# A change to a kernel

A Trainium2 kernel in Tile for eight cores. Each change is traced through the code before it is run; then its result is given, and at the end why.

## The inputs

From the reference program:

~~~python
kernel_name = 'mk_audio_tower_d1_tok_aud1d512_r4_9e9fda'
~~~

The reference program's inputs, by name, type and shape, before any split over the cores:

~~~text
x: bfloat16 [64, 5000]
L0_tok_weight: bfloat16 [16, 5000, 128]
L0_tok_bias: bfloat16 [16, 128]
L0_tok_mask: bfloat16 [5000, 128]
L0_ffn_gate_w: bfloat16 [8, 128]
L0_ffn_gate_b: bfloat16 [8]
L0_ffn_sw1: bfloat16 [2, 512, 128]
L0_ffn_sb1: bfloat16 [2, 512]
L0_ffn_sw2: bfloat16 [2, 128, 512]
L0_ffn_sb2: bfloat16 [2, 128]
L0_ffn_rw1: bfloat16 [8, 512, 128]
L0_ffn_rb1: bfloat16 [8, 512]
L0_ffn_rw2: bfloat16 [8, 128, 512]
L0_ffn_rb2: bfloat16 [8, 128]
~~~

## The kernel

This version passes the check below.

~~~python
import ml_dtypes
import numpy as np
from concourse import mybir
from concourse.masks import make_identity
from concourse.libnrt import PhysicalAddress, get_dma_mask_from_physical, logical_to_physical_core_id
BF = mybir.dt.bfloat16
F32 = mybir.dt.float32
U32 = mybir.dt.uint32
ALU = mybir.AluOpType
ACTF = mybir.ActivationFunctionType
ENG = mybir.EngineType
AX = mybir.AxisListType
GROUPS = [list(range(8))]
NG = 625
PG, JG = 125, 5
PM = 112
BIG = 1e30
SUBS = ((0, 2), (2, 2), (4, 2), (6, 2), (8, 2), (10, 2), (12, 2), (14, 1), (15, 1))
NP = 4
def input_shard_spec():
    g = ("core_a", "core_b", "hbm")
    q = ("core_b", "hbm")
    return {
        "x": (None, g),
        "L0_tok_weight": (None, g, None),
        "L0_tok_mask": (g, None),
        "L0_ffn_rw1": ("core_a", q, None),
        "L0_ffn_rw2": ("core_a", None, q),
        "L0_ffn_sw1": ("core_a", q, None),
        "L0_ffn_sw2": ("core_a", None, q),
        "L0_ffn_rb1": ("core_a", q),
        "L0_ffn_sb1": ("core_a", q),
    }
def _consts():
    a = np.zeros((128, 288), np.float32)
    p = np.arange(128)[:, None]
    q = np.arange(32)[None, :]
    a[:, 0:32] = np.where((p % 32) // 16 == q // 16, 0.0, BIG)
    a[:, 32:160] = np.eye(128) - 1.0 / 128
    for h in range(2):
        for i in range(64):
            a[2 * i + h, 160 + 64 * h + i] = 1.0
    b = np.zeros((128, 143 + 16), np.float32)
    for h in range(2):
        for r in range(8):
            for i in range(8):
                b[h * 64 + r * 8 + i, 15 + 2 * h + 16 * i] = 1.0
                b[h * 64 + r * 8 + i, 143 + 2 * i + h] = 1.0
    c = np.zeros((16, 128), np.float32)
    for e in range(16):
        c[e, e:128:16] = 1.0
    return [m.astype(ml_dtypes.bfloat16) for m in (a, b, c)]
def kernel(tc, ins, outs):
    nc = tc.nc
    out = outs[0]
    x_d, w_d, m_d = ins["x"], ins["L0_tok_weight"], ins["L0_tok_mask"]
    ca_d, cb_d, cc_d = [nc.inline_tensor(m, name=f"kconst{i}") for i, m in enumerate(_consts())]
    with (
        tc.sbuf_pool(name="sb", bufs=1) as sb,
        tc.psum_pool(name="ps", bufs=1) as ps,
        tc.manual_schedule(engines={ENG.PE, ENG.Activation, ENG.DVE, ENG.SP, ENG.Pool}),
    ):
        def st(shape, dt, name):
            return sb.tile(shape, dt, name=name)
        def pt(shape, dt, name, tag):
            return ps.tile(shape, dt, name=name, tag=tag, bufs=1)
        ca = st([128, 288], BF, "ca")
        cb = st([128, 159], BF, "cb")
        cc_ = st([16, 128], BF, "cc_")
        idt = st([128, 128], BF, "idt")
        ident = idt[:]
        bigm = ca[:, 0:32]
        cent = ca[:, 32:160]
        x_s = st([64, NG], BF, "x_s")
        mask = st([PG, JG * 128], BF, "mask")
        wt = st([PG, 16, JG * 128], BF, "wt")
        wm = [st([PG, n, JG * 128], BF, f"wm{i}") for i, (_, n) in enumerate(SUBS)]
        part = [st([64, 256], BF, f"part{i}") for i in range(8)]
        got = [st([128, 256], BF, f"got{i}") for i in range(NP)]
        fin = st([64, 8, 2, 128], BF, "fin")
        zer = st([128, 512], BF, "zer")
        perm = st([128, 128], F32, "perm")
        xT = st([PG, JG, 64], BF, "xT")
        w1n = st([128, 5, 128], BF, "w1n")
        w2n = st([64, 5, 2, 128], BF, "w2n")
        w1c = st([128, 5, 128], BF, "w1c")
        wsh = st([128, 5, 2, 128], BF, "wsh")
        wall = [st([128, 8, 2, 128], BF, f"wall{k}") for k in range(5)]
        tokb = st([16, 128], BF, "tokb")
        b1n = st([5, 128], BF, "b1n")
        b2s = st([128, 128], BF, "b2s")
        gw = st([8, 128], BF, "gw")
        gwc = st([8, 128], BF, "gwc")
        gb = st([8, 1], BF, "gb")
        gwT = st([128, 8], BF, "gwT")
        wT = st([128, 128], BF, "wT")
        t = st([128, 128], BF, "t")
        eps = st([128, 1], F32, "eps")
        iota = st([128, 8], F32, "iota")
        cwe = st([128, 128], BF, "cwe")
        nc.vector.memset(zer[:], 0.0)
        make_identity(nc, idt[:])
        nc.vector.memset(eps[:], 1e-5)
        nc.vector.memset(fin[:], 0.0)
        junk = st([128, 1], F32, "junk")
        nc.scalar.activation(junk[:], eps[:], ACTF.Sqrt)
        wt1 = pt([128, 512], F32, "wps", "W")
        def warm(wps, n, cols=512):
            for _ in range(n):
                nc.tensor.matmul(wps[:, 0:cols], zer[:, 0:128], zer[:, 0:cols], start=True, stop=True)
        with tc.collective(
            replica_groups=GROUPS,
            shared_outs=[g[:] for g in got] + [w[:] for w in wall] + [fin[:]],
            sems=NP + 6,
        ) as cc:
            nc.sync.dma_start(out=mask[0:PM, :], in_=m_d[0 : PM * JG, :].rearrange("(p j) d -> p (j d)", j=JG))
            nc.scalar.dma_start(out=x_s[:], in_=x_d[:, :])
            nc.sync.dma_start(
                out=wt[PM:PG, :, :], in_=w_d[:, PM * JG : NG, :].rearrange("e (p j) d -> p e (j d)", j=JG)
            )
            nc.scalar.dma_start(
                out=mask[PM:PG, :], in_=m_d[PM * JG : NG, :].rearrange("(p j) d -> p (j d)", j=JG)
            )
            for e0, n in SUBS:
                nc.sync.dma_start(
                    out=wt[0:PM, e0 : e0 + n, :],
                    in_=w_d[e0 : e0 + n, 0 : PM * JG, :].rearrange("e (p j) d -> p e (j d)", j=JG),
                )
            nc.sync.dma_start(out=cb[:], in_=cb_d[:, :])
            nc.sync.dma_start(out=cc_[:], in_=cc_d[:, :])
            nc.sync.dma_start(
                out=w2n[:, 0:4, :, :], in_=ins["L0_ffn_rw2"].rearrange("e (p h) f -> p e h f", h=2)
            )
            nc.sync.dma_start(
                out=w2n[:, 4:5, :, :], in_=ins["L0_ffn_sw2"].rearrange("e (p h) f -> p e h f", h=2)
            )
            nc.sync.dma_start(out=w1n[:, 0:4, :], in_=ins["L0_ffn_rw1"].rearrange("e f d -> f e d"))
            nc.sync.dma_start(out=w1n[:, 4:5, :], in_=ins["L0_ffn_sw1"].rearrange("e f d -> f e d"))
            nc.sync.dma_start(out=ca[:], in_=ca_d[:, :])
            nc.gpsimd.dma_start(out=tokb[:], in_=ins["L0_tok_bias"][:, :])
            nc.gpsimd.dma_start(out=gw[:], in_=ins["L0_ffn_gate_w"][:, :])
            nc.gpsimd.dma_start(out=gb[:], in_=ins["L0_ffn_gate_b"][:].rearrange("(e a) -> e a", a=1))
            nc.gpsimd.dma_start(out=b1n[0:4, :], in_=ins["L0_ffn_rb1"][:, :])
            nc.gpsimd.dma_start(out=b1n[4:5, :], in_=ins["L0_ffn_sb1"][:, :])
            nc.gpsimd.memset(wT[:], 0.0)
            nc.gpsimd.memset(t[:, 127:128], 1.0)
            nc.gpsimd.memset(cwe[:], 0.0)
            nc.gpsimd.memset(cwe[:, 8:10], 1.0)
            nc.gpsimd.memset(b2s[:], 0.0)
            nc.sync.dma_start(out=b2s[0:8, :], in_=ins["L0_ffn_rb2"][:, :])
            nc.sync.dma_start(out=b2s[8:10, :], in_=ins["L0_ffn_sb2"][:, :])
            nc.gpsimd.iota(
                iota[:], pattern=[[1, 8]], base=0, channel_multiplier=0, allow_small_or_imprecise_dtypes=True
            )
            warm(wt1, 6)
            xps = pt([PG, JG, 64], BF, "xps", "A2")
            for j in range(JG):
                nc.tensor.transpose(xps[:, j, :], x_s[:, j : NG : JG], idt[0:64, 0:64])
            nc.scalar.copy(xT[:], xps[:])
            warm(wt1, 4)
            incs = {}
            for i, (e0, n) in enumerate(SUBS):
                g, hf = e0 // 4, (e0 % 4) // 2
                off = (e0 % 2) * 128
                nc.vector.tensor_tensor(
                    out=wm[i][:],
                    in0=wt[:, e0 : e0 + n, :],
                    in1=mask[:].unsqueeze(1).to_broadcast([PG, n, JG * 128]),
                    op=ALU.mult,
                )
                po = pt([64, n * 128], F32, f"po{i}", f"A{i % 3}")
                for j in range(JG):
                    nc.tensor.matmul(
                        po[:], xT[:, j, :], wm[i][:, :, j * 128 : (j + 1) * 128],
                        start=(j == 0), stop=(j == JG - 1),
                    )
                pp = part[2 * g + hf]
                nc.scalar.copy(pp[:, off : off + n * 128], po[:])
                if (e0 + n) % 2 == 0:
                    incs[2 * g + hf] = cc.remote_dma_broadcast_einops(
                        got[g][64 * hf : 64 * hf + 64, :], pp[:], remote_sem=cc.sems[g],
                        rearrange="R (S b) f -> S (R b) f", sizes=dict(S=8, b=8),
                    )
            h_ps = pt([128, 128], F32, "h_ps", "B")
            hT_ps = pt([128, 128], F32, "hT_ps", "W")
            nc.tensor.matmul(h_ps[:], cc_[:], tokb[:], start=True, stop=False)
            nc.tensor.matmul(hT_ps[:], tokb[:], cc_[:], start=True, stop=True)
            hT_v = hT_ps[:].rearrange("d (b e) -> d b e", e=16)
            def consume(i):
                cc.wait_inc(cc.sems[i], incs[2 * i] + incs[2 * i + 1], acquire=[got[i][:]])
                for k in range(2):
                    e = 4 * i + k
                    g = got[i][:, k * 128 : (k + 1) * 128]
                    nc.tensor.matmul(
                        hT_v[:, :, e : e + 3 : 2], g, cb[:, 143:159].rearrange("p (b h) -> p b h", h=2),
                        start=False, stop=True, skip_group_check=True,
                    )
                    nc.tensor.matmul(h_ps[:], cb[:, 15 - e : 143 - e], g, start=False, stop=(e == 13))
            nc.vector.tensor_scalar(
                out=gwc[:, 0:127], in0=gw[:, 0:127], scalar1=gw[:, 127:128], scalar2=None, op0=ALU.subtract
            )
            nc.vector.tensor_copy(gwc[:, 127:128], gb[:])
            gp = pt([128, 16], BF, "gp", "A1")
            nc.tensor.transpose(gp[:, 8:13], b1n[:], idt[0:5, 0:5])
            nc.tensor.transpose(gp[:, 0:8], gwc[:], idt[0:8, 0:8])
            nc.vector.tensor_tensor(
                out=w1c[:, :, 0:127], in0=w1n[:, :, 0:127],
                in1=w1n[:, :, 127:128].to_broadcast([128, 5, 127]), op=ALU.subtract,
            )
            nc.vector.tensor_copy(w1c[:, :, 127:128], gp[:, 8:13].unsqueeze(2))
            nc.vector.tensor_copy(gwT[:], gp[:, 0:8])
            wp2 = pt([128, 5, 128], BF, "wp2", "A1")
            for k in range(5):
                for hf in range(2):
                    nc.tensor.transpose(wp2[:, k, 64 * hf : 64 * hf + 64], w2n[:, k, hf, :], idt[0:64, 0:64])
            nc.scalar.copy(
                wsh[:, :, 1, :].rearrange("f e (p h) -> f e h p", h=2),
                wp2[:].rearrange("f e (h p) -> f e h p", h=2),
            )
            consume(0)
            consume(1)
            consume(2)
            consume(3)
            wp1 = pt([128, 5, 128], BF, "wp1", "A0")
            for k in range(5):
                nc.tensor.transpose(wp1[:, k, :], w1c[:, k, :], ident)
            bs1 = st([128, 6], F32, "bs1")
            mv1 = st([128, 2], F32, "mv1")
            hT = st([128, 128], BF, "hT")
            nc.scalar.copy(hT[:], hT_ps[:])
            nc.vector.bn_stats(out=bs1[:], in_=h_ps[:])
            nc.vector.bn_aggr(out=mv1[:], in_=bs1[:])
            nc.vector.tensor_copy(wsh[:, :, 0, :], wp1[:])
            h = st([128, 128], F32, "h")
            nc.scalar.copy(h[:], h_ps[:])
            pq = st([128, 2], F32, "pq")
            nc.scalar.activation(pq[:, 0:1], mv1[:, 1:2], ACTF.Sqrt, bias=eps[:])
            nc.scalar.activation(pq[:, 1:2], mv1[:, 1:2], ACTF.Sqrt, scale=128.0)
            wt2 = pt([128, 512], F32, "wt2", "W")
            hC_ps = pt([128, 128], F32, "hC_ps", "A2")
            nc.tensor.matmul(hC_ps[:], cent, hT[:], start=True, stop=True)
            warm(wt2, 1)
            hC = st([128, 128], BF, "hC")
            nc.vector.tensor_copy(hC[:], hC_ps[:])
            for k in range(5):
                incs[NP + k] = cc.remote_dma_broadcast_einops(
                    wall[k][:].rearrange("p r a d -> p r (a d)"), wsh[:, k, :, :].rearrange("p a d -> p (a d)"),
                    remote_sem=cc.sems[NP + k], repeat="R p f -> S p R f",
                )
            G = pt([128, 32], F32, "G", "A1")
            for g in range(4):
                sl = slice(32 * g, 32 * g + 32)
                nc.tensor.matmul(G[sl, :], hC[:, sl], hC[:, sl], start=True, stop=True, tile_position=(0, 32 * g))
            warm(wt2, 6)
            warm(wt2, 2, 128)
            nc.vector.scalar_tensor_tensor(
                out=pq[:, 1:2], in0=pq[:, 0:1], scalar=1e-12, in1=pq[:, 1:2], op0=ALU.mult, op1=ALU.add
            )
            rq = st([128, 2], F32, "rq")
            nc.vector.reciprocal(out=rq[:], in_=pq[:])
            rrow = st([128, 32], F32, "rrow")
            nc.vector.transpose(out=rrow[:], in_=rq[:, 1:2].to_broadcast([128, 32]))
            P = st([128, 32], F32, "P")
            nc.vector.scalar_tensor_tensor(
                out=P[:], in0=G[:], scalar=rq[:, 1:2], in1=rrow[:], op0=ALU.mult, op1=ALU.mult
            )
            s2 = st([128, 32], F32, "s2")
            nc.vector.scalar_tensor_tensor(
                out=s2[:], in0=P[:], scalar=-1.0, in1=P[:], op0=ALU.mult, op1=ALU.mult
            )
            ns = st([128, 32], F32, "ns")
            nmx = st([128, 1], F32, "nmx")
            nc.vector.tensor_tensor_reduce(
                out=ns[:], in0=bigm, in1=s2[:], scale=1.0, scalar=3e38, op0=ALU.add, op1=ALU.min,
                accum_out=nmx[:],
            )
            ew = st([128, 32], BF, "ew")
            rs = st([128, 1], F32, "rs")
            nc.scalar.activation(ew[:], ns[:], ACTF.Exp, bias=nmx[:], scale=-1.0, accum_out=rs[:])
            xl = st([128, 128], BF, "xl")
            nc.vector.tensor_scalar(
                out=xl[:], in0=h[:], scalar1=mv1[:, 0:1], scalar2=rq[:, 0:1], op0=ALU.subtract, op1=ALU.mult
            )
            for g in range(4):
                sl = slice(32 * g, 32 * g + 32)
                nc.vector.transpose(out=wT[sl, sl], in_=ew[sl, :])
            rr = st([128, 1], F32, "rr")
            nc.vector.reciprocal(out=rr[:], in_=rs[:])
            c_ps = pt([128, 128], F32, "c_ps", "A2")
            nc.tensor.matmul(c_ps[:], wT[:], xl[:], start=True, stop=True)
            warm(wt2, 6)
            nc.vector.tensor_copy(perm[:], ca[:, 160:288])
            h2 = st([128, 128], F32, "h2")
            nc.vector.scalar_tensor_tensor(
                out=h2[:], in0=c_ps[:], scalar=rr[:], in1=h[:], op0=ALU.mult, op1=ALU.add
            )
            bs2 = st([128, 6], F32, "bs2")
            mv2 = st([128, 2], F32, "mv2")
            nc.vector.bn_stats(out=bs2[:], in_=h2[:])
            nc.vector.bn_aggr(out=mv2[:], in_=bs2[:])
            hc = st([128, 128], BF, "hc")
            nc.vector.tensor_scalar(
                out=hc[:, 0:127], in0=h2[:, 0:127], scalar1=mv2[:, 0:1], scalar2=None, op0=ALU.subtract
            )
            sd = st([128, 1], F32, "sd")
            nc.scalar.activation(sd[:], mv2[:, 1:2], ACTF.Sqrt, bias=eps[:])
            nc.scalar.activation(junk[:], eps[:], ACTF.Gelu)
            r2 = st([128, 1], F32, "r2")
            nc.vector.reciprocal(out=r2[:], in_=sd[:])
            nc.vector.tensor_scalar(
                out=t[:, 0:127], in0=hc[:, 0:127], scalar1=r2[:], scalar2=None, op0=ALU.mult
            )
            tT_ps = pt([128, 128], BF, "tT_ps", "B")
            nc.tensor.transpose(tT_ps[:], t[:], ident)
            tT = st([128, 128], BF, "tT")
            nc.vector.tensor_copy(
                tT[:].rearrange("d (h p) -> d h p", h=2), tT_ps[:].rearrange("d (p h) -> d h p", h=2)
            )
            lg_ps = pt([128, 8], F32, "lg_ps", "B")
            nc.tensor.matmul(lg_ps[:], tT[:], gwT[:], start=True, stop=True)
            top = st([128, 8], F32, "top")
            idx = st([128, 8], U32, "idx")
            idf = st([128, 2], F32, "idf")
            hm = st([128, 1], F32, "hm")
            th = st([128, 8], F32, "th")
            sel0 = st([128, 8], F32, "sel0")
            sel1 = st([128, 8], F32, "sel1")
            d1 = st([128, 8], F32, "d1")
            pe = st([128, 8], F32, "pe")
            se = st([128, 1], F32, "se")
            cw = st([128, 8], F32, "cw")
            def gate_a():
                nc.vector.max(out=top[:], in_=lg_ps[:])
                nc.vector.tensor_scalar(out=hm[:], in0=top[:, 0:1], scalar1=-0.5, scalar2=None, op0=ALU.mult)
                nc.vector.max_index(out=idx[:], in_max=top[:], in_values=lg_ps[:])
                nc.vector.tensor_copy(idf[:], idx[:, 0:2])
            def gate_b():
                nc.vector.tensor_scalar(
                    out=sel0[:], in0=iota[:], scalar1=idf[:, 0:1], scalar2=None, op0=ALU.is_equal
                )
                nc.vector.tensor_scalar(out=d1[:], in0=th[:], scalar1=-1.0, scalar2=1.0, op0=ALU.mult, op1=ALU.add)
                nc.vector.tensor_scalar(
                    out=sel1[:], in0=iota[:], scalar1=idf[:, 1:2], scalar2=None, op0=ALU.is_equal
                )
                nc.vector.reciprocal(out=d1[:], in_=d1[:])
                nc.vector.tensor_tensor(out=sel0[:], in0=sel0[:], in1=sel1[:], op=ALU.add)
                nc.vector.tensor_scalar(
                    out=pe[:], in0=d1[:], scalar1=-0.5, scalar2=None, op0=ALU.add, op1=ALU.add, accum_out=se[:]
                )
                nc.vector.reciprocal(out=se[:], in_=se[:])
                for dst in (cwe[:, 0:8], cw[:]):
                    nc.vector.scalar_tensor_tensor(
                        out=dst, in0=pe[:], scalar=se[:], in1=sel0[:], op0=ALU.mult, op1=ALU.mult
                    )
            gate_a()
            acc = [st([128, 128], F32, f"acc{a}") for a in range(2)]
            res = st([128, 128], BF, "res")
            hgs = {}
            def mm1(k):
                cc.wait_inc(cc.sems[NP + k], incs[NP + k], acquire=[wall[k][:]])
                hp = pt([128, 8, 128], F32, f"hp{k}", f"A{k % 3}")
                for r in range(8):
                    nc.tensor.matmul(hp[:, r, :], wall[k][:, r, 0, :], tT[:], start=True, stop=True)
                hg = sb.tile([128, 8, 128], BF, name="hg", tag="hg", bufs=5)
                if k == 0:
                    nc.scalar.activation(th[:], lg_ps[:], ACTF.Tanh, bias=hm[:], scale=0.5)
                nc.scalar.activation(hg[:], hp[:], ACTF.Gelu)
                hgs[k] = hg
            os_ = {}
            def mm2(k, pe_only=False, dve_only=False):
                hg = hgs[k]
                if k < 4:
                    if not dve_only:
                        o = os_[k] = pt([128, 2, 128], F32, f"o{k}", "BW"[k % 2])
                        for a in range(2):
                            for c in range(4):
                                nc.tensor.matmul(
                                    o[:, a, :], hg[:, 4 * a + c, :], wall[k][:, 4 * a + c, 1, :],
                                    start=(c == 0), stop=(c == 3),
                                )
                    if pe_only:
                        return
                    o = os_[k]
                    for a in range(2):
                        e = 4 * a + k
                        if (k, a) == (0, 1):
                            nc.vector.tensor_scalar(
                                out=acc[1][:], in0=o[:, a, :], scalar1=cw[:, e : e + 1], scalar2=None, op0=ALU.mult
                            )
                        else:
                            nc.vector.scalar_tensor_tensor(
                                out=acc[a][:], in0=o[:, a, :], scalar=cw[:, e : e + 1], in1=acc[a][:],
                                op0=ALU.mult, op1=ALU.add,
                            )
                    if k == 3:
                        nc.vector.tensor_tensor(out=acc[0][:], in0=acc[0][:], in1=acc[1][:], op=ALU.add)
                else:
                    for r in range(8):
                        nc.tensor.matmul(osh[:], hg[:, r, :], wall[k][:, r, 1, :], start=False, stop=(r == 7))
                    nc.vector.tensor_tensor(out=res[:], in0=osh[:], in1=acc[0][:], op=ALU.add)
            mm1(0)
            mm1(1)
            mm1(2)
            oh = pt([128, 128], F32, "oh", "W")
            nc.tensor.matmul(oh[:], perm[:], h2[:], start=True, stop=True)
            gate_b()
            nc.vector.tensor_copy(acc[0][:], oh[:])
            cT = st([128, 128], BF, "cT")
            mm2(0, pe_only=True)
            cT_ps = pt([128, 128], BF, "cT_ps", "W")
            nc.tensor.transpose(cT_ps[:], cwe[:], ident)
            nc.vector.tensor_copy(cT[:], cT_ps[:])
            mm2(0, dve_only=True)
            mm1(3)
            mm2(1)
            mm1(4)
            osh = pt([128, 128], F32, "osh", "A2")
            nc.tensor.matmul(osh[:], cT[:], b2s[:], start=True, stop=False)
            mm2(2)
            mm2(3)
            mm2(4)
            for arm in tc.SwitchCoreId([ENG.Pool], n=256):
                rank = arm.logical % 8
                node = arm.node_id_4
                if rank:
                    dst = PhysicalAddress.from_phys(
                        logical_to_physical_core_id(arm.logical - rank, node), node_id=node
                    )
                    mask_ = get_dma_mask_from_physical(arm.pa.phys, dst.phys)
                    for hf in range(2):
                        cc.remote_dma(
                            fin[:, rank, hf, :], res[64 * hf : 64 * hf + 64, :], remote_sem=cc.sems[NP + 5],
                            pid=dst.pnc, routing_id=dst.rid, dma_engine_mask=mask_,
                        )
                else:
                    tot = 0
                    for r in range(1, 8):
                        s = logical_to_physical_core_id(arm.logical + r, node)
                        tot += bin(get_dma_mask_from_physical(s, arm.pa.phys)).count("1")
                    cc.wait_inc(cc.sems[NP + 5], 2 * tot, acquire=[fin[:]])
        outv = out[:, :, :].flatten().rearrange("(r p h d) -> p r h d", r=8, p=64, h=2)
        for hf in range(2):
            nc.sync.dma_start(out=outv[:, 0, hf, :], in_=res[64 * hf : 64 * hf + 64, :])
        nc.scalar.dma_start(
            out=outv[:, 1:8, :, :].rearrange("p r h d -> p r (h d)"),
            in_=fin[:, 1:8, :, :].rearrange("p r h d -> p r (h d)"),
        )
~~~

## The check

Each version is built for the chip and then run in the instruction-level simulator with its race detector on. The run must end, and the outputs must be finite and agree with the reference within bounds. A version can fail by a data race, a semaphore race, a deadlock, NaN or inf, wrong values, a read of memory that it has not written, or a refusal by the build. The simulator fills memory that was never written with NaN and refuses most reads of bytes that still belong to an earlier tile. Tile gives a tile its slot at its first write; tiles of one tag take their slots in the order in which the code first writes them, while other ready work may be reordered; a deadlock over slots is found when the kernel is built.

## Change 1, to the kernel above

~~~diff
--- before.py
+++ after.py
@@ -15,7 +15,7 @@
 PG, JG = 125, 5
 PM = 112
 BIG = 1e30
-SUBS = ((0, 2), (2, 2), (4, 2), (6, 2), (8, 2), (10, 2), (12, 2), (14, 1), (15, 1))
+SUBS = ((0, 2), (2, 2), (4, 2), (6, 2), (8, 2), (10, 2), (12, 1), (13, 1), (14, 1), (15, 1))
 NP = 4
 def input_shard_spec():
     g = ("core_a", "core_b", "hbm")
@@ -84,16 +84,17 @@
         w1n = st([128, 5, 128], BF, "w1n")
         w2n = st([64, 5, 2, 128], BF, "w2n")
         w1c = st([128, 5, 128], BF, "w1c")
-        wsh = st([128, 5, 2, 128], BF, "wsh")
+        w2a = st([128, 2, 128], BF, "w2a")
+        w1a = st([128, 2, 128], BF, "w1a")
+        wsh = st([128, 3, 2, 128], BF, "wsh")
         wall = [st([128, 8, 2, 128], BF, f"wall{k}") for k in range(5)]
         tokb = st([16, 128], BF, "tokb")
-        b1n = st([5, 128], BF, "b1n")
         b2s = st([128, 128], BF, "b2s")
         gw = st([8, 128], BF, "gw")
         gwc = st([8, 128], BF, "gwc")
-        gb = st([8, 1], BF, "gb")
         gwT = st([128, 8], BF, "gwT")
-        wT = st([128, 128], BF, "wT")
+        wT = st([128, 32], BF, "wT")
+        tT = st([128, 128], BF, "tT")
         t = st([128, 128], BF, "t")
         eps = st([128, 1], F32, "eps")
         iota = st([128, 8], F32, "iota")
@@ -103,7 +104,7 @@
         nc.vector.memset(eps[:], 1e-5)
         nc.vector.memset(fin[:], 0.0)
         junk = st([128, 1], F32, "junk")
-        nc.scalar.activation(junk[:], eps[:], ACTF.Sqrt)
+        nc.scalar.activation(junk[:], eps[:], ACTF.Exp)
         wt1 = pt([128, 512], F32, "wps", "W")
         def warm(wps, n, cols=512):
             for _ in range(n):
@@ -122,10 +123,11 @@
                 out=mask[PM:PG, :], in_=m_d[PM * JG : NG, :].rearrange("(p j) d -> p (j d)", j=JG)
             )
             for e0, n in SUBS:
-                nc.sync.dma_start(
-                    out=wt[0:PM, e0 : e0 + n, :],
-                    in_=w_d[e0 : e0 + n, 0 : PM * JG, :].rearrange("e (p j) d -> p e (j d)", j=JG),
-                )
+                for c0, c1 in ((0, 384), (384, 640)) if e0 == 15 else ((0, 640),):
+                    nc.sync.dma_start(
+                        out=wt[0:PM, e0 : e0 + n, c0:c1],
+                        in_=w_d[e0 : e0 + n, 0 : PM * JG, :].rearrange("e (p j) d -> p e (j d)", j=JG)[:, :, c0:c1],
+                    )
             nc.sync.dma_start(out=cb[:], in_=cb_d[:, :])
             nc.sync.dma_start(out=cc_[:], in_=cc_d[:, :])
             nc.sync.dma_start(
@@ -139,11 +141,16 @@
             nc.sync.dma_start(out=ca[:], in_=ca_d[:, :])
             nc.gpsimd.dma_start(out=tokb[:], in_=ins["L0_tok_bias"][:, :])
             nc.gpsimd.dma_start(out=gw[:], in_=ins["L0_ffn_gate_w"][:, :])
-            nc.gpsimd.dma_start(out=gb[:], in_=ins["L0_ffn_gate_b"][:].rearrange("(e a) -> e a", a=1))
-            nc.gpsimd.dma_start(out=b1n[0:4, :], in_=ins["L0_ffn_rb1"][:, :])
-            nc.gpsimd.dma_start(out=b1n[4:5, :], in_=ins["L0_ffn_sb1"][:, :])
-            nc.gpsimd.memset(wT[:], 0.0)
-            nc.gpsimd.memset(t[:, 127:128], 1.0)
+            nc.gpsimd.dma_start(
+                out=gwT[127:128, :], in_=ins["L0_ffn_gate_b"][:].rearrange("(a e) -> a e", a=1)
+            )
+            rb1 = ins["L0_ffn_rb1"].rearrange("(a e) f -> a e f", a=1)
+            nc.gpsimd.dma_start(out=w1a[127:128, :, :], in_=rb1[:, 0:2, :])
+            nc.gpsimd.dma_start(out=wsh[127:128, 0:2, 0, :], in_=rb1[:, 2:4, :])
+            nc.gpsimd.dma_start(
+                out=wsh[127:128, 2:3, 0, :], in_=ins["L0_ffn_sb1"].rearrange("(a e) f -> a e f", a=1)
+            )
+            nc.gpsimd.memset(tT[:], 1.0)
             nc.gpsimd.memset(cwe[:], 0.0)
             nc.gpsimd.memset(cwe[:, 8:10], 1.0)
             nc.gpsimd.memset(b2s[:], 0.0)
@@ -152,7 +159,7 @@
             nc.gpsimd.iota(
                 iota[:], pattern=[[1, 8]], base=0, channel_multiplier=0, allow_small_or_imprecise_dtypes=True
             )
-            warm(wt1, 6)
+            warm(wt1, 7)
             xps = pt([PG, JG, 64], BF, "xps", "A2")
             for j in range(JG):
                 nc.tensor.transpose(xps[:, j, :], x_s[:, j : NG : JG], idt[0:64, 0:64])
@@ -162,12 +169,13 @@
             for i, (e0, n) in enumerate(SUBS):
                 g, hf = e0 // 4, (e0 % 4) // 2
                 off = (e0 % 2) * 128
-                nc.vector.tensor_tensor(
-                    out=wm[i][:],
-                    in0=wt[:, e0 : e0 + n, :],
-                    in1=mask[:].unsqueeze(1).to_broadcast([PG, n, JG * 128]),
-                    op=ALU.mult,
-                )
+                for c0, c1 in ((0, 384), (384, 640)) if e0 == 15 else ((0, 640),):
+                    nc.vector.tensor_tensor(
+                        out=wm[i][:, :, c0:c1],
+                        in0=wt[:, e0 : e0 + n, c0:c1],
+                        in1=mask[:, c0:c1].unsqueeze(1).to_broadcast([PG, n, c1 - c0]),
+                        op=ALU.mult,
+                    )
                 po = pt([64, n * 128], F32, f"po{i}", f"A{i % 3}")
                 for j in range(JG):
                     nc.tensor.matmul(
@@ -197,27 +205,31 @@
                     )
                     nc.tensor.matmul(h_ps[:], cb[:, 15 - e : 143 - e], g, start=False, stop=(e == 13))
             nc.vector.tensor_scalar(
-                out=gwc[:, 0:127], in0=gw[:, 0:127], scalar1=gw[:, 127:128], scalar2=None, op0=ALU.subtract
-            )
-            nc.vector.tensor_copy(gwc[:, 127:128], gb[:])
-            gp = pt([128, 16], BF, "gp", "A1")
-            nc.tensor.transpose(gp[:, 8:13], b1n[:], idt[0:5, 0:5])
-            nc.tensor.transpose(gp[:, 0:8], gwc[:], idt[0:8, 0:8])
-            nc.vector.tensor_tensor(
-                out=w1c[:, :, 0:127], in0=w1n[:, :, 0:127],
-                in1=w1n[:, :, 127:128].to_broadcast([128, 5, 127]), op=ALU.subtract,
-            )
-            nc.vector.tensor_copy(w1c[:, :, 127:128], gp[:, 8:13].unsqueeze(2))
-            nc.vector.tensor_copy(gwT[:], gp[:, 0:8])
-            wp2 = pt([128, 5, 128], BF, "wp2", "A1")
+                out=gwc[:], in0=gw[:], scalar1=gw[:, 127:128], scalar2=None, op0=ALU.subtract
+            )
+            gp = pt([128, 8], BF, "gp", "A1")
+            nc.tensor.transpose(gp[:], gwc[:], idt[0:8, 0:8])
+            nc.vector.tensor_copy(gwT[0:127, :], gp[0:127, :])
+            for k in range(5):
+                nc.vector.tensor_scalar(
+                    out=w1c[:, k, :], in0=w1n[:, k, :], scalar1=w1n[:, k, 127:128], scalar2=None, op0=ALU.subtract
+                )
+            consume(0)
+            wp2 = pt([128, 5, 128], BF, "wp2", "A2")
             for k in range(5):
                 for hf in range(2):
                     nc.tensor.transpose(wp2[:, k, 64 * hf : 64 * hf + 64], w2n[:, k, hf, :], idt[0:64, 0:64])
-            nc.scalar.copy(
-                wsh[:, :, 1, :].rearrange("f e (p h) -> f e h p", h=2),
-                wp2[:].rearrange("f e (h p) -> f e h p", h=2),
-            )
-            consume(0)
+            for dst, k0, k1 in ((w2a[:], 0, 2), (wsh[:, :, 1, :], 2, 5)):
+                nc.scalar.copy(
+                    dst.rearrange("f e (p h) -> f e h p", h=2),
+                    wp2[:, k0:k1, :].rearrange("f e (h p) -> f e h p", h=2),
+                )
+            def share(k, src):
+                incs[NP + k] = cc.remote_dma_broadcast_einops(
+                    wall[k][:].rearrange("p r a d -> p r (a d)"), src.rearrange("p a d -> p (a d)"),
+                    remote_sem=cc.sems[NP + k], repeat="R p f -> S p R f",
+                )
+            share(0, w2a[:])
             consume(1)
             consume(2)
             consume(3)
@@ -230,65 +242,73 @@
             nc.scalar.copy(hT[:], hT_ps[:])
             nc.vector.bn_stats(out=bs1[:], in_=h_ps[:])
             nc.vector.bn_aggr(out=mv1[:], in_=bs1[:])
-            nc.vector.tensor_copy(wsh[:, :, 0, :], wp1[:])
-            h = st([128, 128], F32, "h")
-            nc.scalar.copy(h[:], h_ps[:])
             pq = st([128, 2], F32, "pq")
-            nc.scalar.activation(pq[:, 0:1], mv1[:, 1:2], ACTF.Sqrt, bias=eps[:])
-            nc.scalar.activation(pq[:, 1:2], mv1[:, 1:2], ACTF.Sqrt, scale=128.0)
+            den = st([128, 1], F32, "den")
+            rln = st([128, 1], F32, "rln")
+            rn = st([128, 1], F32, "rn")
+            rn2 = st([128, 1], F32, "rn2")
+            nc.gpsimd.tensor_scalar(
+                out=pq[:, 0:1], in0=mv1[:, 1:2], scalar1=1e-5, scalar2=0.5, op0=ALU.add, op1=ALU.pow
+            )
+            nc.gpsimd.tensor_scalar(
+                out=pq[:, 1:2], in0=mv1[:, 1:2], scalar1=128.0, scalar2=0.5, op0=ALU.mult, op1=ALU.pow
+            )
+            nc.gpsimd.scalar_tensor_tensor(
+                out=den[:], in0=pq[:, 0:1], scalar=1e-12, in1=pq[:, 1:2], op0=ALU.mult, op1=ALU.add
+            )
+            nc.gpsimd.tensor_scalar(out=rn[:], in0=den[:], scalar1=-1.0, scalar2=None, op0=ALU.pow)
+            nc.gpsimd.tensor_scalar(out=rn2[:], in0=den[:], scalar1=-2.0, scalar2=-1.0, op0=ALU.pow, op1=ALU.mult)
+            nc.gpsimd.tensor_scalar(
+                out=rln[:], in0=mv1[:, 1:2], scalar1=1e-5, scalar2=-0.5, op0=ALU.add, op1=ALU.pow
+            )
+            rrow = st([128, 32], F32, "rrow")
+            nc.vector.transpose(out=rrow[:], in_=rn2[:].to_broadcast([128, 32]))
             wt2 = pt([128, 512], F32, "wt2", "W")
-            hC_ps = pt([128, 128], F32, "hC_ps", "A2")
+            hC_ps = pt([128, 128], F32, "hC_ps", "A1")
             nc.tensor.matmul(hC_ps[:], cent, hT[:], start=True, stop=True)
             warm(wt2, 1)
             hC = st([128, 128], BF, "hC")
-            nc.vector.tensor_copy(hC[:], hC_ps[:])
-            for k in range(5):
-                incs[NP + k] = cc.remote_dma_broadcast_einops(
-                    wall[k][:].rearrange("p r a d -> p r (a d)"), wsh[:, k, :, :].rearrange("p a d -> p (a d)"),
-                    remote_sem=cc.sems[NP + k], repeat="R p f -> S p R f",
-                )
-            G = pt([128, 32], F32, "G", "A1")
+            h = st([128, 128], F32, "h")
+            nc.scalar.copy(h[:], h_ps[:])
+            nc.scalar.copy(hC[:], hC_ps[:])
+            nc.scalar.copy(w1a[0:127, :, :], wp1[0:127, 0:2, :])
+            share(1, w1a[:])
+            G = pt([128, 32], F32, "G", "A2")
             for g in range(4):
                 sl = slice(32 * g, 32 * g + 32)
                 nc.tensor.matmul(G[sl, :], hC[:, sl], hC[:, sl], start=True, stop=True, tile_position=(0, 32 * g))
-            warm(wt2, 6)
-            warm(wt2, 2, 128)
-            nc.vector.scalar_tensor_tensor(
-                out=pq[:, 1:2], in0=pq[:, 0:1], scalar=1e-12, in1=pq[:, 1:2], op0=ALU.mult, op1=ALU.add
-            )
-            rq = st([128, 2], F32, "rq")
-            nc.vector.reciprocal(out=rq[:], in_=pq[:])
-            rrow = st([128, 32], F32, "rrow")
-            nc.vector.transpose(out=rrow[:], in_=rq[:, 1:2].to_broadcast([128, 32]))
-            P = st([128, 32], F32, "P")
-            nc.vector.scalar_tensor_tensor(
-                out=P[:], in0=G[:], scalar=rq[:, 1:2], in1=rrow[:], op0=ALU.mult, op1=ALU.mult
-            )
-            s2 = st([128, 32], F32, "s2")
-            nc.vector.scalar_tensor_tensor(
-                out=s2[:], in0=P[:], scalar=-1.0, in1=P[:], op0=ALU.mult, op1=ALU.mult
-            )
+            warm(wt2, 4)
+            A = st([128, 32], F32, "A")
+            nc.scalar.activation(A[:], G[:], ACTF.Square, scale=rn[:])
+            nc.scalar.copy(wsh[0:127, :, 0, :], wp1[0:127, 2:5, :])
+            for k in range(2, 5):
+                share(k, wsh[:, k - 2, :, :])
+            S = st([128, 32], F32, "S")
+            nc.vector.tensor_tensor(out=S[:], in0=A[:], in1=rrow[:], op=ALU.mult)
             ns = st([128, 32], F32, "ns")
             nmx = st([128, 1], F32, "nmx")
             nc.vector.tensor_tensor_reduce(
-                out=ns[:], in0=bigm, in1=s2[:], scale=1.0, scalar=3e38, op0=ALU.add, op1=ALU.min,
+                out=ns[:], in0=bigm, in1=S[:], scale=1.0, scalar=3e38, op0=ALU.add, op1=ALU.min,
                 accum_out=nmx[:],
             )
             ew = st([128, 32], BF, "ew")
             rs = st([128, 1], F32, "rs")
             nc.scalar.activation(ew[:], ns[:], ACTF.Exp, bias=nmx[:], scale=-1.0, accum_out=rs[:])
+            nc.scalar.activation(junk[:], rs[:], ACTF.Gelu)
             xl = st([128, 128], BF, "xl")
             nc.vector.tensor_scalar(
-                out=xl[:], in0=h[:], scalar1=mv1[:, 0:1], scalar2=rq[:, 0:1], op0=ALU.subtract, op1=ALU.mult
-            )
+                out=xl[:], in0=h[:], scalar1=mv1[:, 0:1], scalar2=rln[:], op0=ALU.subtract, op1=ALU.mult
+            )
+            nc.vector.transpose(out=wT[:], in_=ew[:])
+            rr = st([128, 1], F32, "rr")
+            nc.vector.reciprocal(out=rr[:], in_=rs[:])
+            c_ps = pt([128, 128], F32, "c_ps", "A1")
             for g in range(4):
                 sl = slice(32 * g, 32 * g + 32)
-                nc.vector.transpose(out=wT[sl, sl], in_=ew[sl, :])
-            rr = st([128, 1], F32, "rr")
-            nc.vector.reciprocal(out=rr[:], in_=rs[:])
-            c_ps = pt([128, 128], F32, "c_ps", "A2")
-            nc.tensor.matmul(c_ps[:], wT[:], xl[:], start=True, stop=True)
-            warm(wt2, 6)
+                nc.tensor.matmul(
+                    c_ps[sl, :], wT[sl, :], xl[sl, :], start=True, stop=True, tile_position=(32 * g, 32 * g)
+                )
+            warm(wt2, 7)
             nc.vector.tensor_copy(perm[:], ca[:, 160:288])
             h2 = st([128, 128], F32, "h2")
             nc.vector.scalar_tensor_tensor(
@@ -298,23 +318,18 @@
             mv2 = st([128, 2], F32, "mv2")
             nc.vector.bn_stats(out=bs2[:], in_=h2[:])
             nc.vector.bn_aggr(out=mv2[:], in_=bs2[:])
-            hc = st([128, 128], BF, "hc")
+            r2 = st([128, 1], F32, "r2")
+            nc.gpsimd.tensor_scalar(
+                out=r2[:], in0=mv2[:, 1:2], scalar1=1e-5, scalar2=-0.5, op0=ALU.add, op1=ALU.pow
+            )
             nc.vector.tensor_scalar(
-                out=hc[:, 0:127], in0=h2[:, 0:127], scalar1=mv2[:, 0:1], scalar2=None, op0=ALU.subtract
-            )
-            sd = st([128, 1], F32, "sd")
-            nc.scalar.activation(sd[:], mv2[:, 1:2], ACTF.Sqrt, bias=eps[:])
-            nc.scalar.activation(junk[:], eps[:], ACTF.Gelu)
-            r2 = st([128, 1], F32, "r2")
-            nc.vector.reciprocal(out=r2[:], in_=sd[:])
-            nc.vector.tensor_scalar(
-                out=t[:, 0:127], in0=hc[:, 0:127], scalar1=r2[:], scalar2=None, op0=ALU.mult
+                out=t[:], in0=h2[:], scalar1=mv2[:, 0:1], scalar2=r2[:], op0=ALU.subtract, op1=ALU.mult
             )
             tT_ps = pt([128, 128], BF, "tT_ps", "B")
             nc.tensor.transpose(tT_ps[:], t[:], ident)
-            tT = st([128, 128], BF, "tT")
             nc.vector.tensor_copy(
-                tT[:].rearrange("d (h p) -> d h p", h=2), tT_ps[:].rearrange("d (p h) -> d h p", h=2)
+                tT[0:127, :].rearrange("d (h p) -> d h p", h=2),
+                tT_ps[0:127, :].rearrange("d (p h) -> d h p", h=2),
             )
             lg_ps = pt([128, 8], F32, "lg_ps", "B")
             nc.tensor.matmul(lg_ps[:], tT[:], gwT[:], start=True, stop=True)
@@ -356,11 +371,19 @@
             acc = [st([128, 128], F32, f"acc{a}") for a in range(2)]
             res = st([128, 128], BF, "res")
             hgs = {}
+            def W1(k, r):
+                return wall[1][:, r, k, :] if k < 2 else wall[k][:, r, 0, :]
+            def W2(k, r):
+                return wall[0][:, r, k, :] if k < 2 else wall[k][:, r, 1, :]
             def mm1(k):
-                cc.wait_inc(cc.sems[NP + k], incs[NP + k], acquire=[wall[k][:]])
+                if k == 0:
+                    cc.wait_inc(cc.sems[NP], incs[NP], acquire=[wall[0][:]])
+                if k != 1:
+                    z = max(k, 1)
+                    cc.wait_inc(cc.sems[NP + z], incs[NP + z], acquire=[wall[z][:]])
                 hp = pt([128, 8, 128], F32, f"hp{k}", f"A{k % 3}")
                 for r in range(8):
-                    nc.tensor.matmul(hp[:, r, :], wall[k][:, r, 0, :], tT[:], start=True, stop=True)
+                    nc.tensor.matmul(hp[:, r, :], W1(k, r), tT[:], start=True, stop=True)
                 hg = sb.tile([128, 8, 128], BF, name="hg", tag="hg", bufs=5)
                 if k == 0:
                     nc.scalar.activation(th[:], lg_ps[:], ACTF.Tanh, bias=hm[:], scale=0.5)
@@ -375,7 +398,7 @@
                         for a in range(2):
                             for c in range(4):
                                 nc.tensor.matmul(
-                                    o[:, a, :], hg[:, 4 * a + c, :], wall[k][:, 4 * a + c, 1, :],
+                                    o[:, a, :], hg[:, 4 * a + c, :], W2(k, 4 * a + c),
                                     start=(c == 0), stop=(c == 3),
                                 )
                     if pe_only:
@@ -396,7 +419,7 @@
                         nc.vector.tensor_tensor(out=acc[0][:], in0=acc[0][:], in1=acc[1][:], op=ALU.add)
                 else:
                     for r in range(8):
-                        nc.tensor.matmul(osh[:], hg[:, r, :], wall[k][:, r, 1, :], start=False, stop=(r == 7))
+                        nc.tensor.matmul(osh[:], hg[:, r, :], W2(k, r), start=False, stop=(r == 7))
                     nc.vector.tensor_tensor(out=res[:], in0=osh[:], in1=acc[0][:], op=ALU.add)
             mm1(0)
             mm1(1)
~~~

### Trace

1. Hunks in order.
 - SUBS gets ten entries; (12,2) becomes (12,1),(13,1).
 - New tiles w2a, w1a and an early tT; wsh shrinks to [128,3,2,128] and wT to [128,32]; b1n and gb go.
 - The dummy activation becomes Exp.
 - Expert 15's load and mask multiply split at column 384.
 - Bias DMAs now write partition 127 of gwT, w1a and wsh; tT is memset to 1.0.
 - gwc, gp and w1c are rewritten; wp2 moves to tag A2 after consume(0).
 - share() splits the weight broadcasts over wall[0..4].
 - The statistics move to Pool with pow; hC_ps goes to A1 and G to A2; A and S replace P and s2.
 - c_ps becomes four 32x32 tiles on A1.
 - r2 is computed on Pool; tT's copy covers 0:127.
 - W1/W2 and mm1's waits are re-indexed.

2. SUBS. For (12,1): g=3, hf=0, off=0, and 13%2=1, so nothing is sent. For (13,1): g=3, hf=(13%4)//2=0, off=128, and 14%2=0, so part[6] is sent and incs[6] set. (14,1) writes part[7] at 0; (15,1) writes it at 128 and sends it. For (0,2), off=0 and both halves are filled by one 256-column copy. All keys 0..7 exist before consume(3) reads incs[6]+incs[7]. wm still totals 16 rows of 1280 B.

3. Split of e0=15. The pieces 0:384 and 384:640 cover 640 columns in both load and multiply. The matmul j slices, 0:128 to 512:640, lie within them. Partitions 112:125 of wt come from the earlier whole-expert DMA. Nothing is left unwritten.

4. Gate bias. gwT[127:128,:] comes from the bias as [1,8]; gwT[0:127] comes from gp, which has all 128 rows from the [8,128] transpose. The two writes are disjoint and together cover the tile. Column 127 of gwc is now zero, but that row of gp is not copied.

5. First-layer biases. rb1 is viewed as [1,4,128]; experts 0,1 go to w1a[127], experts 2,3 to wsh[127,0:2,0,:], and the shared one to wsh[127,2:3,0,:]. Rows 0:127 come from wp1[0:127,0:2] and wp1[0:127,2:5]. wsh[:,:,1,:] is filled on all 128 partitions from wp2[:,2:5] and w2a from wp2[:,0:2]. Does any share read unwritten bytes? No: every row and half has a writer ahead of the share call.

6. Does tT still feed a constant one into row 127? `nc.gpsimd.memset(tT[:], 1.0)` writes all of it, and the later copy writes only `tT[0:127, :]`. t is now normalised over all 128 columns, and its sum over columns is zero, so subtracting weight 127 from the other weights reproduces the full product. The algebra matches the old path, which wrote 1.0 in t[:,127].

7. Similarity. Before: -(G·rq_i·rq_j)². Now A=(G·rn_i)², rn2=-den^-2, rrow[32g+i,j]=rn2[32g+j], and S=A·rrow gives -G²/(den_i²·den_j²). den is sqrt(var+1e-5)·1e-12+sqrt(128·var), as before. rln=(var+1e-5)^-0.5 replaces rq[:,0:1]. Finite for nonzero variance, and the sign agrees. All operands of these Pool calls (mv1, pq, den, rn, rn2, rln) are SBUF, so the Trainium skill's ban on GpSimd in PSUM is respected. Whether Pool takes pow it does not say.

8. wT. The DVE transposes 32x32 blocks, so wT[32g+q,p]=ew[32g+p,q], all [128,32] written; the removed zero memset served only off-diagonal blocks. The matmul for g=0 reads wT[0:32], xl[0:32] and writes c_ps[0:32]; g=3 uses 96:128 throughout. The old block-diagonal product gives exactly these terms. Tile positions (0,0) to (96,96) match the start partitions of operands and output.

9. Do four row tiles writing one PSUM bank collide? The Trainium skill's PSUM page quotes the vendor that different row tiles may not write one bank at once, while its measured error is for one bank × quadrant, and different quadrants of a bank ran clean for engine pairs. Here each row tile has its own quadrant. start=True clears only the quadrant written, so no group is lost. The vendor's wording leaves a residual risk, as the page's advice to guard by bank would be stricter.

10. Tags. A0: po0, po3, po6, po9, wp1, hp0, hp3. A1: po1, po4, po7, gp, hC_ps, c_ps, hp1, hp4. A2: xps, po2, po5, po8, wp2, G, hp2, osh. Banks: hp is 4 KiB, so three A tags take six, plus B and W: eight, unchanged. Is G blocked by wp2? Its readers are the two Act copies before share(0), needing nothing later. hp0 needs wp1's last reader, the wsh copy on Act; that follows A, which needs G and rn. c_ps waits for the hC copy. No cycle.

11. Queue cycles. Pool computes pq to rln after share(0), needing mv1, hence consume(3), whose peers' sends precede their share(0). share(0) needs wp2, after consume(0) only. share(1) needs w1a on Act, placed after hC. DVE's rrow waits on Pool's rn2, which waits on bn_aggr, issued earlier on DVE. Act's A needs G from PE and rn from Pool, both fed by earlier work. r2 on Pool follows share(4), whose wsh copy comes before Exp on Act. Every edge points back.

12. Walls. wall[0] holds w2 of experts 0,1 and wall[1] their w1; W1(1,r)=wall[1][:,r,1,:], W2(1,r)=wall[0][:,r,1,:]. For k=2, wsh[:,0] lands in wall[2]; k=4 uses wsh[:,2]. mm1(0) waits on sems 4 and 5, mm1(1) none, mm1(2..4) on 6..8; sem 9 remains for fin. One wait per semaphore with one increment group: no ambiguity.

13. h_ps is read by DVE bn_stats and Act's h copy in one bank; both are tracked accesses of one tile, and same-bank pairs of engines are serialised. wp1's readers are now Act only. Square with scale=rn[:] is a legal [128,1] pointer. Gelu of rs merely writes junk.

14. No fault is found. The riskiest new access is the four diagonal tiles writing c_ps; `c_ps[sl, :]` with `tile_position=(32 * g, 32 * g)` keeps them in separate quadrants. Next comes pow on Pool. The forecast is a pass, with a bank conflict or a build refusal as the remaining risks.

Verdict before the run: it passes the check (chance of passing: 80 in 100).

### Result

The version was refused by the build.

~~~text
AssertionError: tensor_scalar on nc.gpsimd: op0=add and op1=pow must each be one of bypass, add, subtract, mult, max, min, is_equal, is_gt, is_ge, is_le, is_lt, the Pool engine's TENSOR_SCALAR op set (neuron-cc: NCC_IXCG966 "Instruction engine check failed (Pool)"; a bit-vector op pair is a Vector-engine-only form there, NCC_IBIR766). not_equal and the bit-vector ops run on nc.vector.tensor_scalar; divide, pow, mod and abs_max on neither engine's tensor_scalar
~~~

## Trying a fix

The build refuses a `tensor_scalar` on `nc.gpsimd` with `op0=add` and `op1=pow`; the first such call traced is the one writing `pq[:, 0:1]`. Its `op1=ALU.pow` is outside the Pool set. The change set this off by replacing the ScalarE `Sqrt` calls. The same slip stands in the calls that write `pq[:, 1:2]`, `rn`, `rn2`, `rln` and, later, `r2`. The message also bars `pow` from the Vector form, so moving engine alone is no cure. A repair must supply two square roots from `mv1`, one from `mv2`, then the inverses and minus the squared inverse. ScalarE `Sqrt` and VectorE `reciprocal`, both used in the passing kernel, supply these. `den` moves to VectorE too, where its form already passed. The new layout, sharing and similarity formula stay.

~~~diff
--- before.py
+++ after.py
@@ -248,18 +248,14 @@
             rn = st([128, 1], F32, "rn")
             rn2 = st([128, 1], F32, "rn2")
-            nc.gpsimd.tensor_scalar(
-                out=pq[:, 0:1], in0=mv1[:, 1:2], scalar1=1e-5, scalar2=0.5, op0=ALU.add, op1=ALU.pow
-            )
-            nc.gpsimd.tensor_scalar(
-                out=pq[:, 1:2], in0=mv1[:, 1:2], scalar1=128.0, scalar2=0.5, op0=ALU.mult, op1=ALU.pow
-            )
-            nc.gpsimd.scalar_tensor_tensor(
+            nc.scalar.activation(pq[:, 0:1], mv1[:, 1:2], ACTF.Sqrt, bias=eps[:])
+            nc.scalar.activation(pq[:, 1:2], mv1[:, 1:2], ACTF.Sqrt, scale=128.0)
+            nc.vector.scalar_tensor_tensor(
                 out=den[:], in0=pq[:, 0:1], scalar=1e-12, in1=pq[:, 1:2], op0=ALU.mult, op1=ALU.add
             )
-            nc.gpsimd.tensor_scalar(out=rn[:], in0=den[:], scalar1=-1.0, scalar2=None, op0=ALU.pow)
-            nc.gpsimd.tensor_scalar(out=rn2[:], in0=den[:], scalar1=-2.0, scalar2=-1.0, op0=ALU.pow, op1=ALU.mult)
-            nc.gpsimd.tensor_scalar(
-                out=rln[:], in0=mv1[:, 1:2], scalar1=1e-5, scalar2=-0.5, op0=ALU.add, op1=ALU.pow
-            )
+            nc.vector.reciprocal(out=rn[:], in_=den[:])
+            nc.vector.scalar_tensor_tensor(
+                out=rn2[:], in0=rn[:], scalar=-1.0, in1=rn[:], op0=ALU.mult, op1=ALU.mult
+            )
+            nc.vector.reciprocal(out=rln[:], in_=pq[:, 0:1])
             rrow = st([128, 32], F32, "rrow")
             nc.vector.transpose(out=rrow[:], in_=rn2[:].to_broadcast([128, 32]))
@@ -320,7 +316,7 @@
             nc.vector.bn_aggr(out=mv2[:], in_=bs2[:])
             r2 = st([128, 1], F32, "r2")
-            nc.gpsimd.tensor_scalar(
-                out=r2[:], in0=mv2[:, 1:2], scalar1=1e-5, scalar2=-0.5, op0=ALU.add, op1=ALU.pow
-            )
+            sd = st([128, 1], F32, "sd")
+            nc.scalar.activation(sd[:], mv2[:, 1:2], ACTF.Sqrt, bias=eps[:])
+            nc.vector.reciprocal(out=r2[:], in_=sd[:])
             nc.vector.tensor_scalar(
                 out=t[:], in0=h2[:], scalar1=mv2[:, 0:1], scalar2=r2[:], op0=ALU.subtract, op1=ALU.mult
~~~

No `pow` remains, and every replacement has a form that the passing kernel used. ScalarE waits for `bn_aggr`, VectorE then waits for the roots, and neither wait depends on a later instruction, so no cycle arises. The added `sd` takes 4 bytes of data per partition. The main risk is a second fault hidden by the refusal: the diagonal `c_ps` tiles in one bank, the one-partition bias loads, or the regrouped weight broadcasts. Chance of passing: 77 in 100.

The patched version passed the check.

The run confirms that `ACTF.Sqrt` with `nc.vector.reciprocal`, as patched, passes the check; the patched version was not run on a chip. The patch cures the fault for the check and gives up the statistics on Pool. The message did not name the `scalar_tensor_tensor` for `den`, so no run shows that its move was needed.

## Why change 1 failed

What decides the case is a property of the instruction alone: each ALU op of a `tensor_scalar` must belong to the op set of the engine that issues it. The rule comes from the build's message. Shapes, memory space, finite values and order do not enter into it, so the sound algebra of step 7 could not save the calls. Before the change no call used pow: roots went through `ACTF.Sqrt` and inverses through `nc.vector.reciprocal`.

On a chip. The build refuses this version, so no program exists and nothing reaches a chip.

The trace in hindsight. Step 7 visited the faulty lines and let them through. It checked the algebra and that the operands lie in SBUF, and left the legality of the op open; step 14 kept it only as a secondary risk behind the `c_ps` tiles. The full op list is not printed in the code, but a sign was there: five new `nc.gpsimd.tensor_scalar` calls on the first statistics and one for `r2` use `ALU.pow`, and no line of the earlier kernel uses pow on any engine. Someone who knows the Pool op set settles it by reading.

Step 9's residual risk over `c_ps` is not what was reported: the patched version leaves those matmuls unchanged, and it passed the simulator. It also keeps the Square with `scale=rn[:]` of step 13, the one-partition bias loads and the regrouped broadcasts, so the check accepts those as well.

To carry over. When a change moves any arithmetic onto `nc.gpsimd.tensor_scalar`, check op0 and op1 of each call against the op set that engine accepts; by the message, pow is on neither Pool's nor the Vector engine's.
